# Row-tiled query and key projection with partial sums through spare weight space

A Trainium2 kernel in Tile, reviewed for correctness before it was run.

## The reference

~~~python
import numpy as np
import jax
import jax.numpy as jnp
def _softmax(x, axis=-1):
    return jax.nn.softmax(x, axis=axis)
def _gelu(x):
    return jax.nn.gelu(x, approximate=True)
def _silu(x):
    return jax.nn.silu(x)
def _sigmoid(x):
    return jax.nn.sigmoid(x)
def _layernorm(x, axis=-1, eps=1e-5):
    m = jnp.mean(x, axis=axis, keepdims=True)
    v = jnp.var(x, axis=axis, keepdims=True)
    return (x - m) / jnp.sqrt(v + eps)
def _scatter_add(tgt, idx, src, axis=0):
    return tgt.at[idx].add(src)
def _segment_sum(src, seg, n):
    return jax.ops.segment_sum(src, seg, n)
kernel_name = 'mk_conv_seq_d2_conv_nchw512_367a32'
def setup_inputs(seed: int = 0):
    np.random.seed(seed)
    _w = jnp.asarray
    def _rec_inputs():
        import jax
        import jax.numpy as jnp
        _gk = jax.random.key(seed)
        x = -0.0002928 + 1 * jax.random.normal(jax.random.fold_in(_gk, 1), (8, 512, 32, 32), jnp.float32)
        return x
    x = _rec_inputs()
    def _L0_conv_setup():
        import jax, jax.numpy as jnp
        import numpy as np
        NHEAD = 8
        GROUPS = 32
        EPS = 1e-05
        def group_norm(x, scale, bias):
            b, c, h, w = x.shape
            xg = x.reshape(b, GROUPS, c // GROUPS, h, w)
            mu = xg.mean(axis=(2, 3, 4), keepdims=True)
            var = xg.var(axis=(2, 3, 4), keepdims=True)
            xg = (xg - mu) * jax.lax.rsqrt(var + EPS)
            return xg.reshape(b, c, h, w) * scale[None, :, None, None] + bias[None, :, None, None]
        key = jax.random.key(seed)
        ks = jax.random.split(key, 3)
        B, C, H, W = (8, 512, 32, 32)
        s = 0.02
        return {'x': jax.random.normal(ks[0], (B, C, H, W), jnp.float32), 'gn1_scale': jnp.ones((C,), jnp.float32), 'gn1_bias': jnp.zeros((C,), jnp.float32), 'w_qkv': jax.random.normal(ks[1], (3 * C, C), jnp.float32) * s, 'b_qkv': jnp.zeros((3 * C,), jnp.float32), 'w_proj': jax.random.normal(ks[2], (C, C), jnp.float32) * s, 'b_proj': jnp.zeros((C,), jnp.float32), 'gn2_scale': jnp.ones((C,), jnp.float32), 'gn2_bias': jnp.zeros((C,), jnp.float32)}
    _L0_conv_all = _L0_conv_setup()
    _L0_conv_in = {k: v for k, v in _L0_conv_all.items() if k in ('gn1_scale', 'gn1_bias', 'w_qkv', 'b_qkv', 'w_proj', 'b_proj', 'gn2_scale', 'gn2_bias', )}
    del _L0_conv_all
    def _L1_conv_setup():
        import jax, jax.numpy as jnp
        import numpy as np
        def _weight_norm(v, g):
            return g[:, None] * v / jnp.linalg.norm(v, axis=1, keepdims=True)
        key = jax.random.key(seed)
        k0, k1, k2 = jax.random.split(key, 3)
        B, C, H, W = (4, 512, 64, 64)
        x = jax.random.normal(k0, (B, C, H, W), dtype=jnp.float32)
        v_qkv = jax.random.normal(k1, (3 * C, C), dtype=jnp.float32) * 0.02
        g_qkv = jnp.ones((3 * C,), dtype=jnp.float32)
        v_out = jax.random.normal(k2, (C, C), dtype=jnp.float32) * 0.02
        g_out = jnp.ones((C,), dtype=jnp.float32)
        return {'x': x, 'v_qkv': v_qkv, 'g_qkv': g_qkv, 'v_out': v_out, 'g_out': g_out}
    _L1_conv_all = _L1_conv_setup()
    _L1_conv_in = {k: v for k, v in _L1_conv_all.items() if k in ('v_qkv', 'g_qkv', 'v_out', 'g_out', )}
    del _L1_conv_all
    return {
        "x": x,
        "L0_conv_gn1_scale": _L0_conv_in["gn1_scale"],
        "L0_conv_gn1_bias": _L0_conv_in["gn1_bias"],
        "L0_conv_w_qkv": _L0_conv_in["w_qkv"],
        "L0_conv_b_qkv": _L0_conv_in["b_qkv"],
        "L0_conv_w_proj": _L0_conv_in["w_proj"],
        "L0_conv_b_proj": _L0_conv_in["b_proj"],
        "L0_conv_gn2_scale": _L0_conv_in["gn2_scale"],
        "L0_conv_gn2_bias": _L0_conv_in["gn2_bias"],
        "L1_conv_v_qkv": _L1_conv_in["v_qkv"],
        "L1_conv_g_qkv": _L1_conv_in["g_qkv"],
        "L1_conv_v_out": _L1_conv_in["v_out"],
        "L1_conv_g_out": _L1_conv_in["g_out"],
    }
def reference(x, L0_conv_gn1_scale, L0_conv_gn1_bias, L0_conv_w_qkv, L0_conv_b_qkv, L0_conv_w_proj, L0_conv_b_proj, L0_conv_gn2_scale, L0_conv_gn2_bias, L1_conv_v_qkv, L1_conv_g_qkv, L1_conv_v_out, L1_conv_g_out):
    import jax
    import jax.numpy as jnp
    def _L0_conv_ref(x, gn1_scale, gn1_bias, w_qkv, b_qkv, w_proj, b_proj, gn2_scale, gn2_bias):
        import jax, jax.numpy as jnp
        import numpy as np
        NHEAD = 8
        GROUPS = 32
        EPS = 1e-05
        def group_norm(x, scale, bias):
            b, c, h, w = x.shape
            xg = x.reshape(b, GROUPS, c // GROUPS, h, w)
            mu = xg.mean(axis=(2, 3, 4), keepdims=True)
            var = xg.var(axis=(2, 3, 4), keepdims=True)
            xg = (xg - mu) * jax.lax.rsqrt(var + EPS)
            return xg.reshape(b, c, h, w) * scale[None, :, None, None] + bias[None, :, None, None]
        b, c, h, w = x.shape
        n = h * w
        ch = c // NHEAD
        hn = group_norm(x, gn1_scale, gn1_bias)
        qkv = jnp.einsum('bchw,oc->bohw', hn, w_qkv) + b_qkv[None, :, None, None]
        qkv = qkv.reshape(b * NHEAD, 3 * ch, n)
        q, k, v = jnp.split(qkv, 3, axis=1)
        scale = ch ** (-0.25)
        wgt = jnp.einsum('bct,bcs->bts', q * scale, k * scale)
        wgt = jax.nn.softmax(wgt, axis=-1)
        a = jnp.einsum('bts,bcs->bct', wgt, v).reshape(b, c, h, w)
        out = jnp.einsum('bchw,oc->bohw', a, w_proj) + b_proj[None, :, None, None]
        out = group_norm(out, gn2_scale, gn2_bias)
        return x + out
    def _L1_conv_ref(x, v_qkv, g_qkv, v_out, g_out):
        import jax, jax.numpy as jnp
        import numpy as np
        def _weight_norm(v, g):
            return g[:, None] * v / jnp.linalg.norm(v, axis=1, keepdims=True)
        B, C, H, W = x.shape
        w_qkv = _weight_norm(v_qkv, g_qkv)
        w_out = _weight_norm(v_out, g_out)
        xt = x.reshape(B, C, H * W)
        qkv = jnp.einsum('oc,bcn->bon', w_qkv, xt)
        rms = jnp.sqrt(jnp.mean(jnp.square(qkv), axis=1, keepdims=True)) + 0.0001
        qkv = qkv / rms
        q, k, v = jnp.split(qkv, 3, axis=1)
        scores = jnp.einsum('bci,bcj->bij', q, k) * C ** (-0.5)
        attn = jax.nn.softmax(scores, axis=-1)
        h = jnp.einsum('bij,bcj->bci', attn, v)
        h = jnp.einsum('oc,bcn->bon', w_out, h).reshape(B, C, H, W)
        return (x + h) * 2.0 ** (-0.5)
    def _gn(v, G=32, eps=1e-5):
        B_, C_, H_, W_ = v.shape
        g = v.reshape(B_, G, C_ // G, H_, W_)
        m = jnp.mean(g, axis=(2, 3, 4), keepdims=True)
        s = jnp.var(g, axis=(2, 3, 4), keepdims=True)
        return ((g - m) / jnp.sqrt(s + eps)).reshape(v.shape)
    def _ln_c(v, eps=1e-6):
        m = jnp.mean(v, axis=1, keepdims=True)
        s = jnp.var(v, axis=1, keepdims=True)
        return (v - m) / jnp.sqrt(s + eps)
    def _ln_t(v, eps=1e-5):
        m = jnp.mean(v, axis=-1, keepdims=True)
        s = jnp.var(v, axis=-1, keepdims=True)
        return (v - m) / jnp.sqrt(s + eps)
    def _to_tokens(v):
        B_, C_, H_, W_ = v.shape
        return v.reshape(B_, C_, H_ * W_).transpose(0, 2, 1)
    def _from_tokens(t, like):
        B_, C_, H_, W_ = like.shape
        return t.transpose(0, 2, 1).reshape(B_, C_, H_, W_)
    x = _L0_conv_ref(x, L0_conv_gn1_scale, L0_conv_gn1_bias, L0_conv_w_qkv, L0_conv_b_qkv, L0_conv_w_proj, L0_conv_b_proj, L0_conv_gn2_scale, L0_conv_gn2_bias)
    x = _L1_conv_ref(x, L1_conv_v_qkv, L1_conv_g_qkv, L1_conv_v_out, L1_conv_g_out)
    return x
_drawn_inputs = setup_inputs
def setup_inputs(seed=0):
    import zlib
    import numpy as np
    out = dict(_drawn_inputs(seed))
    spreads = {'L0_conv_gn1_scale': (1.0, 0.6),
     'L0_conv_gn1_bias': (0.0, 0.1),
     'L0_conv_b_qkv': (0.0, 0.1),
     'L0_conv_b_proj': (0.0, 0.1),
     'L0_conv_gn2_scale': (1.0, 0.2),
     'L0_conv_gn2_bias': (0.0, 0.1),
     'L1_conv_g_qkv': (1.0, 0.2),
     'L1_conv_g_out': (1.0, 0.2)}
    factors = {}
    for name, (base, spread) in spreads.items():
        noise = np.random.default_rng([zlib.crc32(name.encode()), seed]).standard_normal(out[name].shape)
        drawn = base * np.exp(spread * noise) if base else spread * noise
        out[name] = jnp.asarray(drawn.astype(out[name].dtype))
    for name, factor in factors.items():
        out[name] = (out[name] * factor).astype(out[name].dtype)
    return out
~~~

## The kernel before

This version passed the check below.

~~~python
from contextlib import ExitStack
import concourse.bass as bass
import concourse.tile as tile
from concourse import mybir
from concourse.masks import make_identity
from concourse._compat import with_exitstack
F32 = mybir.dt.float32
I32 = mybir.dt.int32
AF = mybir.ActivationFunctionType
ALU = mybir.AluOpType
AX = mybir.AxisListType
P = 128
PSUM = bass.MemoryType.PSUM
DRAM = bass.MemoryType.DRAM
G1S, G1B, BQ, BK, BV, BP, G2S, G2B, GQKV, GOUT, NCOLS = 0, 4, 8, 12, 16, 20, 24, 28, 32, 44, 48
A11, A12, A22, S1, S2, S3, S4 = range(7)
class InOrder:
    def __init__(self, tc, engine):
        self._pin, self._engine = tc.keep_in_program_order, engine
    def __getattr__(self, name):
        call = getattr(self._engine, name)
        return lambda *args, **kw: self._pin(call(*args, **kw))
class Slots:
    def __init__(self, pool, tag, count):
        self.pool, self.free, self.held = pool, [f"{tag}{k}" for k in range(count)], {}
    def take(self, shape, name):
        t = self.pool.tile(shape, F32, tag=(tag := self.free.pop(0)), name=name)
        self.held[name] = tag
        return t
    def give(self, name):
        self.free.append(self.held.pop(name))
@with_exitstack
def attention_blocks_kernel(
    ctx: ExitStack,
    tc: tile.TileContext,
    x: bass.AP,
    gn1_scale: bass.AP,
    gn1_bias: bass.AP,
    w_qkv: bass.AP,
    b_qkv: bass.AP,
    w_proj: bass.AP,
    b_proj: bass.AP,
    gn2_scale: bass.AP,
    gn2_bias: bass.AP,
    v_qkv: bass.AP,
    g_qkv: bass.AP,
    v_out: bass.AP,
    g_out: bass.AP,
    out: bass.AP,
):
    nc = tc.nc
    B, C, H, W = x.shape
    N = H * W
    NH, D, GROUPS = 8, C // 8, 32
    CI, NT, HN = C // P, N // P, N // 2
    GS = C // GROUPS
    EPS = 1e-5
    QSCALE0 = D ** -0.5
    QSCALE1 = C ** -0.5
    xv = x.rearrange("b (ci p) h w -> b p ci (h w)", p=P)
    ov = out.rearrange("b (ci p) h w -> b p ci (h w)", p=P)
    const = ctx.enter_context(tc.tile_pool(name="const", bufs=1))
    slots = Slots(ctx.enter_context(tc.tile_pool(name="slots", bufs=1)), "s", 7)
    weights = ctx.enter_context(tc.tile_pool(name="weights", bufs=1))
    pair = ctx.enter_context(tc.tile_pool(name="pair", bufs=2))
    prob = ctx.enter_context(tc.tile_pool(name="prob", bufs=2))
    block = ctx.enter_context(tc.tile_pool(name="block", bufs=2))
    sum_pool = ctx.enter_context(tc.tile_pool(name="sums", bufs=2))
    small = ctx.enter_context(tc.tile_pool(name="small", bufs=3))
    dram = ctx.enter_context(tc.tile_pool(name="dram", bufs=1, space=DRAM))
    ps_s = ctx.enter_context(tc.tile_pool(name="ps_s", bufs=3, space=PSUM))
    ps_m = ctx.enter_context(tc.tile_pool(name="ps_m", bufs=2, space=PSUM))
    PE, VE, AC, PO, SY = (InOrder(tc, e) for e in (nc.tensor, nc.vector, nc.scalar, nc.gpsimd, nc.sync))
    def big(name, lead=CI):
        return slots.take([P, lead, CI * N // lead], name)
    def wide(name):
        return ps_s.tile([P, 2, HN], F32, tag="sc", name=name)
    def bank(name, n=HN):
        return ps_m.tile([P, n], F32, tag="mm", name=name)
    def matmuls(pm, terms):
        for k, (lhsT, rhs) in enumerate(terms):
            PE.matmul(pm, lhsT, rhs, start=(k == 0), stop=(k == len(terms) - 1))
            if k % 2:
                yield
    def run(pieces):
        for _ in pieces:
            pass
    w0v = w_qkv.rearrange("(j hh t d) c -> t hh d j c", hh=2, t=3, d=D)
    w0rows = {}
    x0 = big("hn_0")
    rows_kq, rows_vp = big("rows_kq", 2 * CI), big("rows_vp", 2 * CI)
    w0rows[1], w0rows[0] = rows_kq[:, :CI, :], rows_kq[:, CI:, :]
    w0rows[2], wprow = rows_vp[:, :CI, :], rows_vp[:, CI:, :]
    def load_w0(t):
        for hh in range(2):
            SY.dma_start(out=w0rows[t][hh * D : (hh + 1) * D], in_=w0v[t, hh])
    rows = const.tile([NCOLS, P], F32, name="rows")
    for r0, vec in (
        (G1S, gn1_scale), (G1B, gn1_bias), (BP, b_proj), (G2S, gn2_scale), (G2B, gn2_bias),
        (GQKV, g_qkv), (GOUT, g_out),
    ):
        n = vec.shape[0] // P
        AC.dma_start(out=rows[r0 : r0 + n, :], in_=vec.rearrange("(r p) -> r p", p=P))
    bv = b_qkv.rearrange("(j hh t d) -> t j hh d", hh=2, t=3, d=D)
    for t in range(3):
        for hh in range(2):
            AC.dma_start(out=rows[BQ + 4 * t : BQ + 4 * t + 4, hh * D : (hh + 1) * D], in_=bv[t, :, hh, :])
    def load_x(b, xt, ci):
        SY.dma_start(out=xt[:, ci, :], in_=xv[b, :, ci, :])
    for ci in range(CI):
        load_x(0, x0, ci)
    for t in (2, 1, 0):
        load_w0(t)
    qk_rows, vo_rows = big("w1_qk", 2 * CI), big("w1_vo", 2 * CI)
    v1v = v_qkv.rearrange("(t j p) c -> t p j c", t=3, p=P)
    SY.dma_start(out=qk_rows[:, :CI, :], in_=v1v[0])
    SY.dma_start(out=qk_rows[:, CI:, :], in_=v1v[1])
    SY.dma_start(out=vo_rows[:, :CI, :], in_=v1v[2])
    SY.dma_start(out=vo_rows[:, CI:, :], in_=v_out.rearrange("(j p) c -> p j c", p=P))
    SY.dma_start(out=wprow, in_=w_proj.rearrange("(j p) c -> p j c", p=P))
    ident = const.tile([P, P], F32, name="ident")
    make_identity(nc, ident)
    NG = P // GS
    member = const.tile([P, NG], F32, name="member")
    VE.tensor_reduce(member, ident.rearrange("p (g s) -> p g s", s=GS), AX.X, ALU.add)
    gavg = const.tile([P, NG, GS], F32, name="gavg")
    VE.memset(gavg, 1.0 / GS)
    for g in range(NG):
        VE.tensor_scalar(gavg[:, g, :], gavg[:, g, :], member[:, g : g + 1], None, ALU.mult)
    gavg = gavg.rearrange("p g s -> p (g s)")
    ones = const.tile([P, P], F32, name="ones")
    VE.memset(ones, 1.0)
    root2 = const.tile([P, P], F32, name="root2")
    VE.memset(root2, 2.0 ** 0.5)
    shift = const.tile([P, 1], F32, name="shift")
    VE.memset(shift, -16.0)
    cols = const.tile([P, NCOLS], F32, name="cols")
    bqs = const.tile([P, CI], F32, name="bqs")
    def col(base, i):
        return cols[:, base + i : base + i + 1]
    def rsqrt_steps(r, v, n, name):
        t = small.tile([P, 4 * CI], F32, tag="rs_t", name=f"rs_{name}")[:, :n]
        VE.tensor_scalar(r.bitcast(I32), v.bitcast(I32), -0.5, 1597463007.0, ALU.mult, ALU.add)
        for _ in range(3):
            VE.tensor_mul(t, r, v)
            VE.tensor_mul(t, t, r)
            VE.tensor_scalar(t, t, -0.5, 1.5, ALU.mult, ALU.add)
            VE.tensor_mul(r, r, t)
            yield
    def rsqrt(r, v, n, name):
        run(rsqrt_steps(r, v, n, name))
    CH = C // 2
    places = {
        "qk": ("qk", [P, 2, CI, C]), "score": ("qk", [P, 7, 2, CH]),
        "v": ("v", [P, CI, C]), "value": ("v", [P, 7, 2, CH]),
        "proj": ("p", [P, CI, C]), "gram": ("p", [P, CI, C]),
    }
    far = {name: dram.tile(shape, F32, tag=f"far_{name}", name=f"far_{name}") for name, (_, shape) in places.items()}
    near = {}
    def place(name, b):
        tag, shape = places[name]
        near[name] = weights.tile(shape, F32, tag=f"w_{tag}", name=f"{name}_{b}")
        return near[name]
    def fetch(name, b):
        SY.dma_start(out=place(name, b), in_=far[name])
    def turn(wrows, dst, k):
        for half in range(2):
            pt = ps_s.tile([P, 2, CI, P], F32, tag="sc", name=f"wT_{k}_{half}")
            for jj in range(2):
                for ci in range(CI):
                    PE.transpose(pt[:, jj, ci, :], wrows[:, 2 * half + jj, ci * P : (ci + 1) * P], ident)
            o = dst[:, :, 2 * half * P : 2 * (half + 1) * P].rearrange("p ci (jj o) -> p jj ci o", jj=2)
            for jj in range(2):
                if jj:
                    AC.copy(o[:, jj], pt[:, jj])
                else:
                    VE.tensor_copy(o[:, jj], pt[:, jj])
    def gn_stats(st, src, k):
        VE.bn_stats(st[:, k, :], src[:, k * HN : (k + 1) * HN])
    class GroupNorm:
        def __init__(self, mv, n, g0, b0, name):
            self.mv, self.n, self.g0, self.b0, self.name = mv, n, g0, b0, name
        def new(self, tag):
            return small.tile([P, CI], F32, tag=f"gn_{tag}", name=f"{tag}_{self.name}")[:, : self.n]
        def means(self):
            mv, n = self.mv, self.n
            pm = bank(f"pm_{self.name}")
            PE.matmul(pm[:, :n], gavg, mv[:, :, 0], start=True, stop=True)
            self.mean, self.d = self.new("mean"), self.new("d")
            VE.tensor_copy(self.mean, pm[:, :n])
            VE.tensor_sub(self.d, mv[:, :, 0], self.mean)
            VE.tensor_mul(self.d, self.d, self.d)
            VE.tensor_add(self.d, self.d, mv[:, :, 1])
        def coeff_steps(self):
            n = self.n
            pv = bank(f"pv_{self.name}")
            PE.matmul(pv[:, :n], gavg, self.d, start=True, stop=True)
            ve, self.a, self.c = self.new("ve"), self.new("a"), self.new("c")
            VE.tensor_scalar_add(ve, pv[:, :n], EPS)
            yield from rsqrt_steps(self.a, ve, n, self.name)
            VE.tensor_mul(self.a, self.a, cols[:, self.g0 : self.g0 + n])
            VE.tensor_mul(self.c, self.mean, self.a)
            VE.tensor_sub(self.c, cols[:, self.b0 : self.b0 + n], self.c)
        def coeffs(self):
            run(self.coeff_steps())
            return self.a, self.c
    class Norm1:
        def __init__(self, b, xt):
            self.b, self.xt = b, xt
            self.st = small.tile([P, CI, 2, 6], F32, tag="gn_st1", name=f"st1_{b}")
            self.mv = small.tile([P, CI, 2], F32, tag="gn_mv1", name=f"mv1_{b}")
            self.gn = GroupNorm(self.mv, CI, G1S, G1B, f"1_{b}")
        def stats(self, ci, k):
            gn_stats(self.st[:, ci], self.xt[:, ci, :], k)
        def means(self):
            for ci in range(CI):
                VE.bn_aggr(self.mv[:, ci, :], self.st[:, ci])
            self.gn.means()
        def apply(self, ci, engine):
            xs, a, c = self.xt[:, ci, :], self.gn.a[:, ci : ci + 1], self.gn.c[:, ci : ci + 1]
            if engine is AC:
                AC.activation(xs, xs, AF.Identity, bias=c, scale=a)
            else:
                engine.tensor_scalar(xs, xs, a, c, ALU.mult, ALU.add)
    RG, TG = 2, 2 * P
    NB = N // P
    STEPS, LAG = CI * NB, 5
    halves = (slice(0, D), slice(D, P))
    def project_qk(b, j, hn):
        qk = pair.tile([P, 2, N], F32, tag="qk", name=f"qk_{b}_{j}")
        kp = qk[:, 1, :].rearrange("p (be m) -> p be m", be=4)
        def pieces():
            for t in (1, 0):
                w = near["qk"][:, t]
                for th in range(2):
                    hs = slice(th * HN, (th + 1) * HN)
                    pm = bank(f"pqk_{b}_{j}_{t}_{th}")
                    run(matmuls(pm, [(w[:, ci, j * P : (j + 1) * P], hn[:, ci, hs]) for ci in range(CI)]))
                    if t == 0:
                        AC.activation(qk[:, 0, hs], pm, AF.Identity, bias=bqs[:, j : j + 1], scale=QSCALE0)
                    else:
                        AC.activation(
                            kp[:, :, th * P : (th + 1) * P],
                            pm.rearrange("p (m be) -> p be m", be=4),
                            AF.Identity,
                            bias=col(BK, j),
                        )
                    yield
        return qk, pieces()
    def project_v0(b, hn, v):
        for t2 in range(NT // 2):
            pm = wide(f"pv0_{b}_{t2}")
            for k in range(2):
                t = 2 * t2 + k
                run(matmuls(pm[:, k, :], [(hn[:, ci, t * P : (t + 1) * P], near["v"][:, ci, :]) for ci in range(CI)]))
                if k:
                    AC.copy(v[:, 2 * t2 : 2 * t2 + 2, :], pm)
                yield
    class Heads:
        def __init__(self, b, hn, v, qk):
            self.b, self.hn, self.v, self.a = b, hn, v, None
            self.qk = {0: qk}
            self.pT, self.ps, self.waiting = {}, None, None
        def scores(self, i):
            j, r = divmod(i, NB)
            qk = self.qk[j]
            self.ps = [ps_s.tile([P, N], F32, tag="sc", name=f"s0_{self.b}_{i}_{hh}") for hh in range(2)]
            for c in range(2):
                cs = slice(c * HN, (c + 1) * HN)
                for hh in range(2):
                    PE.matmul(
                        self.ps[hh][:, cs],
                        qk[halves[hh], 0, r * P : (r + 1) * P],
                        qk[halves[hh], 1, cs],
                        start=True,
                        stop=True,
                    )
        def softmax(self, i):
            p = prob.tile([P, 4, 2, N // 4], F32, tag="p", name=f"p0_{self.b}_{i}")
            tot = small.tile([P, 2], F32, tag="tot", name=f"tt0_{self.b}_{i}")
            for hh in range(2):
                ps = self.ps[hh]
                nmax = small.tile([P, 1], F32, tag=f"nmax{hh}", name=f"nm0_{self.b}_{i}_{hh}")
                VE.tensor_reduce(nmax, ps, AX.X, ALU.max, negate=True)
                AC.activation(
                    p[:, :, hh, :], ps.rearrange("p (be m) -> p be m", be=4), AF.Exp, bias=nmax, accum_out=tot[:, hh : hh + 1]
                )
            self.now = (i, p, tot)
        def turn(self):
            if self.waiting is None:
                return
            i, p = self.waiting
            self.waiting = None
            g, r = divmod(i, RG)
            if r == 0:
                self.pT[g] = slots.take([P, RG, 4, 2, NT, 32], f"pT_{self.b}_{g}")
            pb = block.tile([P, 4, 2, N // 4], F32, tag="pb", name=f"pb_{self.b}_{i}")
            VE.transpose(pb, p)
            for q in (0, 2, 1, 3):
                SY.dma_start(
                    out=self.pT[g][:, r, q].rearrange("p hh B j -> p (hh B j)"),
                    in_=pb[32 * q : 32 * q + 32].rearrange("p be hh m -> p be (hh m)"),
                )
        def scale(self):
            i, p, tot = self.now
            VE.reciprocal(tot, tot)
            for hh in range(2):
                PO.tensor_scalar(p[:, :, hh, :], p[:, :, hh, :], tot[:, hh : hh + 1], 1.0, ALU.mult, ALU.mult)
            self.waiting = (i, p)
        def values(self, g):
            j, t0 = g // (NB // RG), g % (NB // RG) * TG
            po = bank(f"po0_{self.b}_{g}", TG)
            if self.a is None:
                self.a = big(f"a_{self.b}")
            for s in range(NT):
                for hh in range(2):
                    ch = (2 * j + hh) * D
                    PE.matmul(
                        po[halves[hh], :],
                        self.v[:, s, ch : ch + D],
                        self.pT[g][:, :, :, hh, s, :],
                        start=(s == 0),
                        stop=(s == NT - 1),
                    )
            AC.activation(self.a[:, j, t0 : t0 + TG], po, AF.Identity, bias=col(BV, j))
            slots.give(f"pT_{self.b}_{g}")
            del self.pT[g]
        def step(self, i, fill=(), later=()):
            self.softmax(i)
            if i >= LAG and (i - LAG) % RG == 0:
                self.values((i - LAG) // RG)
            for f in fill:
                f()
            if i + 1 < STEPS:
                self.scores(i + 1)
            self.turn()
            self.scale()
            for f in later:
                f()
    def out_terms(a, j, th, cis):
        hs = slice(th * HN, (th + 1) * HN)
        return [(near["proj"][:, ci, j * P : (j + 1) * P], a[:, ci, hs]) for ci in cis]
    def project_out_half(b, h, o):
        for j in range(CI):
            for th in range(2):
                pm = bank(f"ph_{b}_{j}_{th}")
                run(matmuls(pm, out_terms(h.a, j, th, range(CI // 2))))
                AC.activation(o[:, j, th * HN : (th + 1) * HN], pm, AF.Identity, bias=col(BP, j))
            yield
    class OutBegun:
        def __init__(self, b, h):
            self.pm = {}
            for j in range(CI - 1):
                self.pm[j] = wide(f"pp_{b}_{j}")
                for th in range(2):
                    for lhsT, rhs in out_terms(h.a, j, th, [CI // 2]):
                        PE.matmul(self.pm[j][:, th, :], lhsT, rhs, start=True, stop=False)
    def finish_layer0(b, h, xt, v0, o=None, begun=None):
        half = o is not None
        if not half:
            o = big(f"o_{b}")
        def project_out(j, th, pm):
            terms = out_terms(h.a, j, th, range(CI // 2, CI) if half else range(CI))
            if half and j in begun.pm:
                PE.matmul(pm[:, th, :], *terms[1], start=False, stop=True)
            else:
                run(matmuls(pm[:, th, :], terms))
        norms = {}
        def norm(j):
            st = small.tile([P, 2, 6], F32, tag="gn_st2", name=f"st2_{b}_{j}")
            mv = small.tile([P, 1, 2], F32, tag="gn_mv2", name=f"mv2_{b}_{j}")
            for k in range(2):
                gn_stats(st, o[:, j, :], k)
            VE.bn_aggr(mv[:, 0, :], st)
            norms[j] = GroupNorm(mv, 1, G2S + j, G2B + j, f"2_{b}_{j}")
        def apply(j):
            a, c = norms[j].coeffs()
            AC.activation(o[:, j, :], o[:, j, :], AF.Identity, bias=c, scale=a)
        def add(j):
            VE.tensor_add(xt[:, j, :], xt[:, j, :], o[:, j, :])
        for j in range(CI):
            pm = begun.pm[j] if half and j in begun.pm else wide(f"pp_{b}_{j}")
            project_out(j, 0, pm)
            if j > 1:
                apply(j - 2)
            project_out(j, 1, pm)
            if j > 1:
                add(j - 2)
            if half:
                VE.tensor_add(o[:, j, :], o[:, j, :], pm.rearrange("p a f -> p (a f)"))
            else:
                AC.activation(o[:, j, :], pm.rearrange("p a f -> p (a f)"), AF.Identity, bias=col(BP, j))
            if j:
                norms[j - 1].means()
            norm(j)
        next(v0, None)
        apply(CI - 2)
        next(v0, None)
        fetch("gram", b)
        add(CI - 2)
        norms[CI - 1].means()
        next(v0, None)
        apply(CI - 1)
        add(CI - 1)
        run(v0)
        slots.give(f"a_{b}")
        slots.give(f"o_{b}")
    class Seven:
        half, drains = None, []
        def __init__(self, name, width, left, right, c, last, swap=False):
            self.name, self.width, self.left, self.right, self.swap = name, width, left, right, swap
            self.c, self.last = c, last
        def product(self, a, b, drain):
            first = Seven.half is None
            if first:
                tile_ = wide(f"p7_{self.name}_{b}")
                pm, Seven.half = tile_[:, 0], tile_[:, 1]
            else:
                pm, Seven.half = Seven.half, None
            pm = pm[:, : self.width]
            for h in range(2):
                l, r = self.left(a, h), self.right(b, h)
                if self.swap:
                    l, r = r, l
                PE.matmul(pm, l, r, start=(h == 0), stop=(h == 1))
            Seven.drains.append(lambda: drain(pm))
            if not first:
                Seven.drain()
        @staticmethod
        def drain():
            for f in Seven.drains:
                f()
            Seven.drains = []
        def steps(self):
            c, add, last = self.c, VE.tensor_add, self.last
            def c21(pm):
                add(c["21"], c["22"], pm)
                last("21")
            def both(pm):
                add(c["22"], c["22"], pm)
                last("22")
                add(c["12"], c["12"], pm)
            def c12(pm):
                add(c["12"], c["12"], pm)
                last("12")
            def c11(pm):
                add(c["11"], c["11"], pm)
                last("11")
            for a, b, drain in (
                (A11, "B11", lambda pm: AC.copy(c["11"], pm)),
                (S2, "T2", lambda pm: add(c["12"], c["11"], pm)),
                (S3, "T3", lambda pm: add(c["22"], c["12"], pm)),
                (A22, "T4", c21),
                (S1, "T1", both),
                (S4, "B22", c12),
                (A12, "B21", c11),
            ):
                self.product(a, b, drain)
                yield
    class Layer1:
        def __init__(self, b, xt):
            self.b, self.xt = b, xt
            self.t12, self.t34 = (block.tile([P, 2, 2, HN], F32, tag="pb", name=f"t{k}_{b}") for k in (12, 34))
            self.e, self.sums = {}, {}
        def right(self, cols):
            first, second = cols, slice(HN + cols.start, HN + cols.stop)
            def operand(name, h):
                if name[0] == "B":
                    return self.xt[:, 2 * (name[1] == "2") + h, second if name[2] == "2" else first]
                tile_, k = {"T1": (self.t12, 0), "T2": (self.t12, 1), "T3": (self.t34, 0), "T4": (self.t34, 1)}[name]
                return tile_[:, k, h, cols]
            return operand
        def sum_x(self, j):
            xt, t12, t34 = self.xt, self.t12, self.t34
            m, (t1, t2) = j % 2, (slice(0, HN), slice(HN, N))
            if j < 2:
                VE.tensor_sub(t12[:, 0, m], xt[:, m, t2], xt[:, m, t1])
            else:
                VE.tensor_sub(t12[:, 1, m], xt[:, j, t2], t12[:, 0, m])
                VE.tensor_sub(t34[:, 0, m], xt[:, j, t2], xt[:, m, t2])
                VE.tensor_sub(t34[:, 1, m], xt[:, j, t1], t12[:, 1, m])
        def project(self):
            b, xt = self.b, self.xt
            v = self.v = big(f"v1_{b}", NT)
            xy = prob.tile([P, 2, N], F32, tag="p", name=f"xy_{b}")
            acc, part = xy[:, 0, :], xy[:, 1, :]
            for cj in range(CI):
                py = wide(f"py_{b}_{cj}")
                for th in range(2):
                    hs = slice(th * HN, (th + 1) * HN)
                    run(matmuls(py[:, th, :], [(near["gram"][:, ci, cj * P : (cj + 1) * P], xt[:, ci, hs]) for ci in range(cj + 1)]))
                self.sum_x(cj)
                VE.tensor_mul(part if cj else acc, py.rearrange("p a f -> p (a f)"), xt[:, cj, :])
                if cj:
                    VE.tensor_add(acc, acc, part)
            if b + 1 < B:
                fetch("proj", b + 1)
            ss = ps_m.tile([P, NT, 2], F32, tag="mm", name=f"ss_{b}")
            rinv = self.rinv = small.tile([P, NT], F32, tag="rinv", name=f"rinv_{b}")
            ms = small.tile([P, NT], F32, tag="ms", name=f"ms_{b}")
            rrow = part
            waiting = []
            def square_sums():
                for t in range(NT):
                    PE.matmul(ss[:, t, :], acc[:, t * P : (t + 1) * P], ones[:, :2], start=True, stop=True)
                VE.tensor_scalar(ms, ss[:, :, 0], 1.0 / (3 * C), 0.0, ALU.mult, ALU.max)
                rsqrt(rinv, ms, NT, f"r_{b}")
                VE.tensor_mul(rinv, rinv, ms)
                VE.tensor_scalar_add(rinv, rinv, 1e-4)
                VE.reciprocal(rinv, rinv)
            def broadcast():
                pr = ps_s.tile([P, NT, P], F32, tag="sc", name=f"pr_{b}")
                for t in range(NT):
                    PE.matmul(pr[:, t, :], rinv[:, t : t + 1].to_broadcast([P, P]), ident, start=True, stop=True)
                AC.copy(rrow, pr.rearrange("p a c -> p (a c)"))
                for f in waiting:
                    f()
                waiting.clear()
                self.rrow = rrow
            self.rrow = None
            u = self.u = big(f"u_{b}")
            e = self.e = [None, None]
            halves_ = (slice(0, HN), slice(HN, N))
            def score_unit(m):
                w = near["score"]
                c = {f"{i + 1}{th + 1}": u[:, m + 2 * i, halves_[th]] for i in range(2) for th in range(2)}
                def last(which):
                    def scale(to=c[which], by=rrow[:, halves_[int(which[1]) - 1]]):
                        PO.tensor_mul(to, to, by)
                    if self.rrow is None:
                        waiting.append(scale)
                    else:
                        scale()
                return Seven(
                    f"u_{b}_{m}", HN,
                    lambda k, h: w[:, k, h, m * P : (m + 1) * P], self.right(slice(0, HN)), c, last,
                )
            def value_unit(m):
                w = near["value"]
                c = {f"{i + 1}{th + 1}": v[:, m + 4 * th, i * CH : (i + 1) * CH] for i in range(2) for th in range(2)}
                def last(which):
                    if which[0] == "1":
                        t = m + 4 * (which == "12")
                        AC.activation(v[:, t, :], v[:, t, :], AF.Copy, scale=rinv[:, t : t + 1])
                return Seven(
                    f"v_{b}_{m}", CH,
                    lambda k, h: w[:, k, h, :], self.right(slice(m * P, (m + 1) * P)), c, last, swap=True,
                )
            def sum_u():
                s12 = prob.tile([P, 2, 2, HN], F32, tag="p", name=f"s12_{b}")
                s34 = prob.tile([P, 2, 2, HN], F32, tag="p", name=f"s34_{b}")
                q1, q2 = halves_
                VE.tensor_add(s12[:, 0], u[:, :2, q2], u[:, 2:, q2])
                VE.tensor_sub(s12[:, 1], s12[:, 0], u[:, :2, q1])
                VE.tensor_sub(s34[:, 0], u[:, :2, q1], u[:, :2, q2])
                VE.tensor_sub(s34[:, 1], u[:, 2:, q1], s12[:, 1])
                self.s12, self.s34 = s12, s34
                for th in range(2):
                    e[th] = big(f"e_{b}_{th}", NT)
                    self.sums[th] = sum_pool.tile([P, HN], F32, tag="esum", name=f"esum_{b}_{th}")
            def weight_unit(m):
                def left(k, h):
                    if k in (A11, A12, A22):
                        return u[:, 2 * (k != A11) + h, halves_[k == A22]]
                    return {S1: self.s12[:, 0], S2: self.s12[:, 1], S3: self.s34[:, 0], S4: self.s34[:, 1]}[k][:, h, :]
                c = {f"{th + 1}{i + 1}": e[th][:, m + 4 * i, :] for i in range(2) for th in range(2)}
                def last(which):
                    th, t = int(which[0]) - 1, m + 4 * (int(which[1]) - 1)
                    et, esum = c[which], self.sums[th]
                    AC.activation(et, et, AF.Exp, bias=shift, scale=rinv[:, t : t + 1])
                    done[th].append(et)
                    if len(done[th]) == 2:
                        PO.tensor_add(esum, *done[th])
                    elif len(done[th]) > 2:
                        PO.tensor_add(esum, esum, et)
                return Seven(f"e_{b}_{m}", HN, left, self.right(slice(m * P, (m + 1) * P)), c, last, swap=True)
            done = ([], [])
            for m in range(2):
                for k, _ in enumerate(score_unit(m).steps()):
                    if (m, k) == (0, 2):
                        square_sums()
                    elif (m, k) == (1, 0):
                        broadcast()
            if b + 1 < B:
                fetch("qk", b + 1)
            for m in range(4):
                run(value_unit(m).steps())
                if m == 1:
                    sum_u()
            if b + 1 < B:
                fetch("v", b + 1)
            for m in range(4):
                run(weight_unit(m).steps())
            Seven.drain()
            Seven.half = None
            slots.give(f"u_{b}")
        def total(self, th):
            pe = ps_s.tile([P, HN], F32, tag="sc", name=f"pe_{self.b}_{th}")
            PE.matmul(pe, root2, self.sums[th], start=True, stop=True)
            VE.reciprocal(self.sums[th], pe)
        def products(self, th, c):
            self.po = bank(f"po1_{self.b}_{th}_{c}")
            e = self.e[th]
            run(matmuls(self.po, [(self.v[:, t, c * P : (c + 1) * P], e[:, t, :]) for t in (0, 4, 1, 5, 2, 6, 7, 3)]))
        def keep(self, th, c):
            hs = slice(th * HN, (th + 1) * HN)
            VE.tensor_mul(self.po, self.po, self.sums[th])
            VE.scalar_tensor_tensor(self.xt[:, c, hs], self.xt[:, c, hs], 2.0 ** -0.5, self.po, ALU.mult, ALU.add)
            if th == 1:
                SY.dma_start(out=ov[self.b, :, c, :], in_=self.xt[:, c, :])
    place("qk", 0)
    place("v", 0)
    def turn_w0(t, name):
        near_t, far_t = (near["v"], far["v"]) if t == 2 else (near["qk"][:, t], far["qk"][:, t])
        turn(w0rows[t], near_t, name)
        SY.dma_start(out=far_t, in_=near_t)
    norm1 = Norm1(0, x0)
    for ci in range(CI):
        for k in range(2):
            norm1.stats(ci, k)
    pcol = bank("pcol", NCOLS)
    PE.transpose(pcol, rows, ident[:NCOLS, :NCOLS])
    VE.tensor_copy(cols, pcol)
    VE.tensor_scalar_mul(bqs, cols[:, BQ : BQ + CI], QSCALE0)
    norm1.means()
    norm1.gn.coeffs()
    for ci in range(CI):
        norm1.apply(ci, AC if ci % 2 else VE)
    turn_w0(2, "v")
    v0_0 = big("v0_0", NT)
    v0 = project_v0(0, x0, v0_0)
    for _ in range(NT // 2):
        next(v0)
    turn_w0(1, "k")
    turn_w0(0, "q")
    wrows = [qk_rows[:, j, :] for j in range(2 * CI)] + [vo_rows[:, j, :] for j in range(2 * CI)]
    nrm = [small.tile([P, 2 * CI], F32, tag="wn_n", name=f"wn_{k}") for k in range(2)]
    ss = [small.tile([P, 2 * CI], F32, tag="wn_ss", name=f"wss_{k}") for k in range(2)]
    def norm_rows(k):
        rsqrt(nrm[k], ss[k], 2 * CI, f"w1_{k}")
        VE.tensor_mul(nrm[k], nrm[k], cols[:, GQKV + 8 * k : GQKV + 8 * (k + 1)])
        for i in range(2 * CI):
            wrow = wrows[2 * CI * k + i]
            VE.tensor_scalar(wrow, wrow, nrm[k][:, i : i + 1], None, ALU.mult)
    qk0, todo = project_qk(0, 0, x0)
    for k in range(CI):
        next(todo)
        for i in range(CI * k, CI * (k + 1)):
            sq = prob.tile([P, C], F32, tag="p", name=f"w1_{i}")
            AC.activation(sq, wrows[i], AF.Square, accum_out=ss[i // 8][:, i % 8 : i % 8 + 1])
        if k % 2:
            norm_rows(k // 2)
    def prep_layer1():
        slots.give("rows_kq")
        woT = rows_vp[:, :CI, :]
        done1 = big("done1", 2 * CI)
        score, value = done1[:, :CI, :], done1[:, CI:, :]
        wq, wk, wv, wo = (wrows[k * CI : (k + 1) * CI] for k in range(4))
        def product(left, right, ci, c0, name):
            pm = bank(f"{name}_{ci}")
            run(matmuls(pm[:, c0:], [(l[:, ci * P : (ci + 1) * P], r[:, c0:]) for l, r in zip(left, right)]))
            return pm
        for ci in range(CI):
            VE.tensor_scalar_mul(score[:, ci, :], product(wq, wk, ci, 0, "pA"), QSCALE1)
        turn(vo_rows[:, CI:, :], woT, "o")
        for ci in range(CI):
            AC.copy(value[:, ci, :], product(wv, [woT[:, o, :] for o in range(CI)], ci, 0, "pB"))
        for k, (name, w) in enumerate((("score", score), ("value", value))):
            pool, tag = ((block, "pb"), (prob, "p"))[k]
            s7 = [pool.tile([P, 4, 2, CH], F32, tag=tag, name=f"{name}7_{i}") for i in range(2)]
            q = [[w[:, 2 * j : 2 * j + 2, i * CH : (i + 1) * CH] for j in range(2)] for i in range(2)]
            op = [s7[i // 4][:, i % 4] for i in range(7)]
            VE.tensor_add(op[S1], q[1][0], q[1][1])
            VE.tensor_sub(op[S2], op[S1], q[0][0])
            VE.tensor_sub(op[S3], q[0][0], q[1][0])
            VE.tensor_sub(op[S4], q[0][1], op[S2])
            for i, part in ((A11, q[0][0]), (A12, q[0][1]), (A22, q[1][1])):
                PO.tensor_copy(op[i], part)
            SY.dma_start(out=far[name][:, :4], in_=s7[0])
            SY.dma_start(out=far[name][:, 4:], in_=s7[1][:, :3])
        done2 = big("done2", 2 * CI)
        gram, proj = done2[:, :CI, :], done2[:, CI:, :]
        VE.memset(gram, 0.0)
        for ci in range(CI):
            c0 = ci * P
            pg = product(wrows[: 3 * CI], wrows[: 3 * CI], ci, c0, "pG")
            VE.tensor_copy(gram[:, ci, c0 : c0 + P], pg[:, c0 : c0 + P])
            if c0 + P < C:
                VE.tensor_scalar_mul(gram[:, ci, c0 + P :], pg[:, c0 + P :], 2.0)
        turn(wprow, proj, "p")
        SY.dma_start(out=far["gram"], in_=gram)
        SY.dma_start(out=far["proj"], in_=proj)
        for name in ("w1_qk", "w1_vo", "rows_vp", "done1", "done2"):
            slots.give(name)
        fetch("proj", 0)
    prep_layer1()
    heads = Heads(0, x0, v0_0, qk0)
    fills = [[lambda: next(v0)] for _ in range(CI)]
    laters = [[] for _ in range(CI)]
    heads.scores(0)
    for b in range(B):
        hn, more = heads.hn, b + 1 < B
        todo = iter(())
        for i in range(STEPS):
            j, r = divmod(i, NB)
            fill = [lambda: next(todo, None)] if (i - LAG) % RG else []
            later = []
            if i < CI:
                fill, later = fills[i] + fill, laters[i]
            if r == 0:
                if j + 1 < CI:
                    heads.qk[j + 1], todo = project_qk(b, j + 1, hn)
                elif more:
                    qk_next, todo = project_qk(b + 1, 0, hn_next)
                if j + 1 == CI:
                    slots.give(f"hn_{b}")
                    if not more:
                        o_last = big(f"o_{b}")
                        todo = project_out_half(b, heads, o_last)
            if more:
                if i == LAG:
                    hn_next = big(f"hn_{b + 1}")
                    norm1 = Norm1(b + 1, hn_next)
                if LAG <= i < LAG + CI:
                    later.append(lambda: load_x(b + 1, hn_next, i - LAG))
                k = i - LAG - 2
                if 0 <= k < 2 * CI:
                    later.append(lambda: norm1.stats(k // 2, k % 2))
                elif k == 2 * CI:
                    later.append(norm1.means)
                elif k == 2 * CI + 1:
                    coeffs = norm1.gn.coeff_steps()
                    later.append(lambda: next(coeffs))
                elif 1 < k - 2 * CI < 5:
                    later.append(lambda: next(coeffs, None))
                elif 0 <= k - 2 * CI - 5 < CI:
                    later.append(lambda: norm1.apply(k - 2 * CI - 5, PO))
            if i == STEPS - NB + 1:
                xt = big(f"x_{b}")
            if 0 <= i - (STEPS - NB + 1) < CI:
                later.append(lambda: load_x(b, xt, i - (STEPS - NB + 1)))
            heads.step(i, fill, later)
        v0 = iter(())
        if more:
            v0_next = big(f"v0_{b + 1}", NT)
            v0 = project_v0(b + 1, hn_next, v0_next)
        next(v0, None)
        heads.values(STEPS // RG - 2)
        heads.turn()
        fetch("score", b)
        for _ in range(3):
            next(v0, None)
        begun = None if more else OutBegun(b, heads)
        heads.values(STEPS // RG - 1)
        slots.give(f"v0_{b}")
        finish_layer0(b, heads, xt, v0, *(() if more else (o_last, begun)))
        fetch("value", b)
        one = Layer1(b, xt)
        one.project()
        for c in range(CI):
            one.products(0, c)
            if c == 0:
                one.total(0)
            one.keep(0, c)
            if c == 1:
                one.total(1)
        slots.give(f"e_{b}_0")
        if more:
            heads = Heads(b + 1, hn_next, v0_next, qk_next)
            heads.scores(0)
            fills = [[lambda c=c: one.products(1, c)] for c in range(CI)]
            laters = [[lambda c=c: one.keep(1, c)] for c in range(CI)]
            def done(b=b):
                for name in (f"v1_{b}", f"e_{b}_1", f"x_{b}"):
                    slots.give(name)
            laters[CI - 1].append(done)
        else:
            for c in range(CI):
                one.products(1, c)
                one.keep(1, c)
_INS = [
    "x",
    "L0_conv_gn1_scale", "L0_conv_gn1_bias", "L0_conv_w_qkv", "L0_conv_b_qkv", "L0_conv_w_proj", "L0_conv_b_proj",
    "L0_conv_gn2_scale", "L0_conv_gn2_bias",
    "L1_conv_v_qkv", "L1_conv_g_qkv", "L1_conv_v_out", "L1_conv_g_out",
]
_OUTS = [((8, 512, 32, 32), "float32")]
def kernel(**inputs):
    import numpy as _np
    import concourse.bacc as _bacc
    import concourse.tile as _tile
    from concourse import mybir as _mybir
    from concourse.bass_utils import run_bass_kernel_spmd as _run
    nc = _bacc.Bacc("TRN2", target_bir_lowering=False, num_devices=1)
    arrays, args = {}, []
    for name in _INS:
        a = _np.ascontiguousarray(inputs[name])
        arrays[f"in_{name}_dram"] = a
        args.append(nc.dram_tensor(f"in_{name}_dram", a.shape, _mybir.dt.from_np(a.dtype), kind="ExternalInput").ap())
    for i, (shape, dtype) in enumerate(_OUTS):
        dt = _mybir.dt.from_np(_np.dtype(dtype))
        args.append(nc.dram_tensor(f"out_{i}_dram", shape, dt, kind="ExternalOutput").ap())
    with _tile.TileContext(nc) as tc:
        attention_blocks_kernel(tc, *args)
    r = _run(nc, [arrays], core_ids=[0])
    got = tuple(r.results[0][f"out_{i}_dram"] for i in range(len(_OUTS)))
    return got[0]
~~~

## The change

The query and key projections that fill the softmax steps are recast as K=64 matmuls on the two row halves of the PE array, the tiling that `scores` already uses. Two row tiles can then run side by side into two PSUM banks, and the weight load of one can hide behind the other. Each piece covers both halves of N for two of the four channel chunks. The first pair's sum is drained into `qk`; the second is drained into the unused tail of the `w_v` slot and added on GpSimd late in the same step. Four pieces per head pair remain, so the fill schedule is unchanged.

~~~diff
--- before.py
+++ after.py
@@ -151,16 +151,23 @@
         run(rsqrt_steps(r, v, n, name))
     CH = C // 2
     places = {
         "qk": ("qk", [P, 2, CI, C]), "score": ("qk", [P, 7, 2, CH]),
-        "v": ("v", [P, CI, C]), "value": ("v", [P, 7, 2, CH]),
+        "v": ("v", [P, 7, 2, CH]), "value": ("v", [P, 7, 2, CH]),
         "proj": ("p", [P, CI, C]), "gram": ("p", [P, CI, C]),
     }
-    far = {name: dram.tile(shape, F32, tag=f"far_{name}", name=f"far_{name}") for name, (_, shape) in places.items()}
+    far = {
+        name: dram.tile([P, CI, C] if name == "v" else shape, F32, tag=f"far_{name}", name=f"far_{name}")
+        for name, (_, shape) in places.items()
+    }
     near = {}
     def place(name, b):
         tag, shape = places[name]
         near[name] = weights.tile(shape, F32, tag=f"w_{tag}", name=f"{name}_{b}")
+        if name == "v":
+            flat = near[name].rearrange("p k h c -> p (k h c)")
+            near["v#"] = flat[:, CI * C :]
+            near[name] = flat[:, : CI * C].rearrange("p (ci c) -> p ci c", ci=CI)
         return near[name]
     def fetch(name, b):
         SY.dma_start(out=place(name, b), in_=far[name])
     def turn(wrows, dst, k):
@@ -245,8 +252,47 @@
                             AF.Identity,
                             bias=col(BK, j),
                         )
                     yield
+        return qk, pieces()
+    def project_rows(b, j, hn):
+        qk = pair.tile([P, 2, N], F32, tag="qk", name=f"qk_{b}_{j}")
+        spare = near["v#"]
+        def order(ap, t):
+            return ap.rearrange("p (m be) -> p be m", be=4) if t else ap.rearrange("p (be m) -> p be m", be=4)
+        def pieces():
+            for t in (1, 0):
+                w = near["qk"][:, t]
+                to = [
+                    qk[:, 1, :].rearrange("p (be m) -> p be m", be=4)[:, :, th * P : (th + 1) * P] if t
+                    else order(qk[:, 0, th * HN : (th + 1) * HN], 0)
+                    for th in range(2)
+                ]
+                scale = 1.0 if t else QSCALE0
+                bias = col(BK, j) if t else bqs[:, j : j + 1]
+                for kh in range(2):
+                    pms = [bank(f"pqk_{b}_{j}_{t}_{kh}_{th}") for th in range(2)]
+                    for c in range(2):
+                        ci = 2 * kh + c
+                        for swap in range(2):
+                            for r in range(2):
+                                th = r ^ swap
+                                PE.matmul(
+                                    pms[th],
+                                    w[halves[r], ci, j * P : (j + 1) * P],
+                                    hn[halves[r], ci, th * HN : (th + 1) * HN],
+                                    start=(c == 0 and swap == 0),
+                                    stop=(c == 1 and swap == 1),
+                                )
+                    adds = []
+                    for th in range(2):
+                        if kh == 0:
+                            AC.activation(to[th], order(pms[th], t), AF.Identity, bias=bias, scale=scale)
+                        else:
+                            more_ = spare[:, th * HN : (th + 1) * HN].rearrange("p (be m) -> p be m", be=4)
+                            AC.activation(more_, order(pms[th], t), AF.Copy, scale=scale)
+                            adds.append((to[th], more_))
+                    yield lambda adds=adds: [PO.tensor_add(a, a, m) for a, m in adds]
         return qk, pieces()
     def project_v0(b, hn, v):
         for t2 in range(NT // 2):
             pm = wide(f"pv0_{b}_{t2}")
@@ -702,22 +748,24 @@
         hn, more = heads.hn, b + 1 < B
         todo = iter(())
         for i in range(STEPS):
             j, r = divmod(i, NB)
-            fill = [lambda: next(todo, None)] if (i - LAG) % RG else []
+            due = []
+            fill = [lambda: due.append(next(todo, None))] if (i - LAG) % RG else []
             later = []
             if i < CI:
                 fill, later = fills[i] + fill, laters[i]
             if r == 0:
                 if j + 1 < CI:
-                    heads.qk[j + 1], todo = project_qk(b, j + 1, hn)
+                    heads.qk[j + 1], todo = project_rows(b, j + 1, hn)
                 elif more:
-                    qk_next, todo = project_qk(b + 1, 0, hn_next)
+                    qk_next, todo = project_rows(b + 1, 0, hn_next)
                 if j + 1 == CI:
                     slots.give(f"hn_{b}")
                     if not more:
                         o_last = big(f"o_{b}")
                         todo = project_out_half(b, heads, o_last)
+            later.append(lambda: [f() for f in due if f])
             if more:
                 if i == LAG:
                     hn_next = big(f"hn_{b + 1}")
                     norm1 = Norm1(b + 1, hn_next)
~~~

## The check

The check is the build for the chip, then a run in the instruction-level simulator with its race detector on. The run must end, and the outputs must be finite and agree with the reference within bounds. The ways it can end:

A. it passes
B. a data race: two accesses to the same memory (SBUF, PSUM or DRAM) that nothing orders, a PSUM bank conflict among them
C. a semaphore race: a wait that different increments can meet, or an increment or clear that is not ordered with a wait and can change what the wait sees
D. deadlock or hang: instructions wait on each other for ever, whether the build finds the cycle, the simulator stops, or the run times out
E. NaN or inf turns up in an output or on the way
F. wrong values: finite, but they differ from the reference by more than the check allows
G. a read of memory that was never written or still holds another tile's data, or an access out of bounds
H. the build refuses the kernel: no space, an operand or instruction that the hardware rules do not allow, or a check of the builder such as low-precision accumulation
I. the chip stops the program with an error

## The review, before the run

**PSUM groups.** In one piece the writes run (r0,th0), (r1,th1), (r0,th1), (r1,th0), then again for c=1. `start=(c == 0 and swap == 0)` fires once per bank and `stop=(c == 1 and swap == 1)` once per bank. Each bank receives four K=64 products, and the two `kh` passes cover `ci` 0,1 and 2,3. Each `[P, 512]` fp32 tile is exactly one bank, so neither start clears the other bank's bits.

**Row tiles on one bank.** (r1,th1) is followed at once by (r0,th1). The Trainium skill's PSUM page says writes from different row tiles into one bank and quadrant can collide if they overlap in time. `swap` separates the pair that is meant to overlap, but not this hand-over. Matmuls start and complete in program order on one engine, so a detector that trusts PE order sees an ordered accumulation. One that models row-tile overlap could object. `scores` is no precedent, because there each row half keeps its own banks.

**Slots of tag "mm" (bufs=2).** A piece now needs both slots at once.
- For b ≥ 1, steps 0 and 2 run `one.products(1, c)` first. Its `po` is held until `keep(1, c)`, which comes later in the same step.
- Three tiles therefore want two slots, and the first write of `pms[1]` waits for a `keep` emitted after it.
- VE reaches that `keep` through two `tensor_reduce`, a possible `transpose` and `reciprocal`. These need `scores(i)` (already issued), the exps (ahead of the piece on AC) and the previous step's PO scaling.
- None of them needs the stalled matmul or `scores(i+1)`. PE stalls but no cycle forms, provided `keep_in_program_order` binds each engine separately.
- `values` on odd steps is freed by its AC activation.

**Piece count.** Fill runs on even i, so steps 8j, 8j+2, 8j+4 and 8j+6 take exactly the four yields. The last add is emitted in `later` of step 8j+6. `scores(8j+8)` is issued in step 8j+7, after it. `qk_next` finishes in step 30, before the next batch's `scores(0)`.

**Closures.** `due`, `todo` and `later` are late-bound but run within their own iteration. `project_out_half` yields None, which `if f` filters out. A kh=0 piece returns an empty add list.

**Spare space.** The tile has 7·2·256 = 3584 floats, `v` uses 2048, and the tail has 1536, of which 1024 are used.
- AC writes `more_` before PO reads it, so nothing stale or unwritten is read.
- Reuse for t=0 is an ordinary WAR that Tile tracks.
- `spare` is taken from `v_b`, which stays in place until `fetch("value", b)`. That fetch must wait for every accessor, the PO adds included.
- The `w_v` slot was already this large because of `value`, so SBUF does not grow. `far["v"]` keeps `[P, CI, C]`, which matches the view that `place` returns.

**Layout.** For t=1, `to[th]`, `order(pms[th], 1)` and `more_` are all `[P,4,128]` in (be, m) order, as in the old path. For t=0 all are contiguous.

**Numerics.** The bias is added once, in kh=0, and the scale is applied in both passes. Everything stays fp32.

**Legality.** K=64 operands at partitions 0 and 64 already occur in `scores`. GpSimd touches only SBUF. `AF.Copy` with a scale is already used.

**qk rotation (bufs=2).** The first write of `qk[j+1]` comes in step 8j. The last read of `qk[j-1]` is `scores(8j-1)`, issued in step 8j-2.

Least trusted: the mixed row-tile accumulation in `pms[th]`, then the forward slot wait at steps 0 and 2. Neither yields a definite fault on reading.

A 63%, B 14%, C 1%, D 11%, E 1%, F 3%, G 2%, H 4%, I 1%

Forecast: A

## The result

The version failed with a data race.

~~~text
PsumBankConflict: PSUM bank conflict (core 0): PE WRITE(pqk_0_1_1_0_1_605) and the earlier PE WRITE(pqk_0_1_1_0_1_605) both use PSUM bank 6, partitions 0-31, and nothing orders them: the earlier instruction is PE instruction #205 and engine PE is only synchronized with PE instructions through #195. PSUM collision: two Tensor Engine matmuls from different row tiles (stationary operands at SBUF partitions 64 and 0, tiling mode 64x128) write the same PSUM bank quadrant (partitions 0-127 and 0-127) without ordering. The PE array runs different row tiles of one tiling mode concurrently; on trn2 this is NRT error 1004 (PSUM_COLLISION) at 4 or more fp32 columns per matmul and silently wrong sums at 1-2 columns. Order the two with a semaphore wait, or put them on different banks. (neuron-cc's scheduler fences such pairs, in a pass concourse does not run; Tile serializes the accesses to each PSUM bank.)
Prior Instruction I-607 :  PE Matmult out=[dt.float32@pqk_0_1_1_0_1_605_set:[[512, 128], [1, 512]]] in=[dt.float32@hn_0_87_set+262656:[[4096, 64], [1, 512]], dt.float32@qk_0_152_set+264320:[[4096, 64], [1, 128]]] start_tensor_calc=True stop_tensor_calc=False tile_size=(64, 128) tile_position=(64, 0) 
Current Instruction I-608 :  PE Matmult out=[dt.float32@pqk_0_1_1_0_1_605_set:[[512, 128], [1, 512]]] in=[dt.float32@hn_0_87_set+512:[[4096, 64], [1, 512]], dt.float32@qk_0_152_set+2176:[[4096, 64], [1, 128]]] start_tensor_calc=False stop_tensor_calc=False tile_size=(64, 128) tile_position=(0, 0) 
~~~

## The repair

A later version passed the same check. Against the failing version:

~~~diff
--- before.py
+++ after.py
@@ -256,42 +256,33 @@
         return qk, pieces()
     def project_rows(b, j, hn):
         qk = pair.tile([P, 2, N], F32, tag="qk", name=f"qk_{b}_{j}")
+        kp = qk[:, 1, :].rearrange("p (be m) -> p be m", be=4)
         spare = near["v#"]
-        def order(ap, t):
-            return ap.rearrange("p (m be) -> p be m", be=4) if t else ap.rearrange("p (be m) -> p be m", be=4)
         def pieces():
             for t in (1, 0):
                 w = near["qk"][:, t]
-                to = [
-                    qk[:, 1, :].rearrange("p (be m) -> p be m", be=4)[:, :, th * P : (th + 1) * P] if t
-                    else order(qk[:, 0, th * HN : (th + 1) * HN], 0)
-                    for th in range(2)
-                ]
                 scale = 1.0 if t else QSCALE0
                 bias = col(BK, j) if t else bqs[:, j : j + 1]
-                for kh in range(2):
-                    pms = [bank(f"pqk_{b}_{j}_{t}_{kh}_{th}") for th in range(2)]
-                    for c in range(2):
-                        ci = 2 * kh + c
-                        for swap in range(2):
-                            for r in range(2):
-                                th = r ^ swap
-                                PE.matmul(
-                                    pms[th],
-                                    w[halves[r], ci, j * P : (j + 1) * P],
-                                    hn[halves[r], ci, th * HN : (th + 1) * HN],
-                                    start=(c == 0 and swap == 0),
-                                    stop=(c == 1 and swap == 1),
-                                )
-                    adds = []
-                    for th in range(2):
-                        if kh == 0:
-                            AC.activation(to[th], order(pms[th], t), AF.Identity, bias=bias, scale=scale)
-                        else:
-                            more_ = spare[:, th * HN : (th + 1) * HN].rearrange("p (be m) -> p be m", be=4)
-                            AC.activation(more_, order(pms[th], t), AF.Copy, scale=scale)
-                            adds.append((to[th], more_))
-                    yield lambda adds=adds: [PO.tensor_add(a, a, m) for a, m in adds]
+                for th in range(2):
+                    hs = slice(th * HN, (th + 1) * HN)
+                    pms = [bank(f"pqk_{b}_{j}_{t}_{th}_{r}") for r in range(2)]
+                    for ci in range(CI):
+                        for r in range(2):
+                            PE.matmul(
+                                pms[r],
+                                w[halves[r], ci, j * P : (j + 1) * P],
+                                hn[halves[r], ci, hs],
+                                start=(ci == 0),
+                                stop=(ci == CI - 1),
+                            )
+                    to, rest = qk[:, 0, hs], spare[:, hs]
+                    if t:
+                        to = kp[:, :, th * P : (th + 1) * P]
+                        rest = rest.rearrange("p (be m) -> p be m", be=4)
+                        pms = [pm.rearrange("p (m be) -> p be m", be=4) for pm in pms]
+                    AC.activation(to, pms[0], AF.Identity, bias=bias, scale=scale)
+                    AC.activation(rest, pms[1], AF.Copy, scale=scale)
+                    yield lambda to=to, rest=rest: PO.tensor_add(to, to, rest)
         return qk, pieces()
     def project_v0(b, hn, v):
         for t2 in range(NT // 2):
~~~

## Why

**Where it happens.** The tile name `pqk_0_1_1_0_1` follows `f"pqk_{b}_{j}_{t}_{kh}_{th}"`, so b=0, j=1, t=1, kh=0, th=1. This is the first piece of the first `project_rows` generator. Head pair 0 of batch 0 still goes through `project_qk`. The generator is made at step 0, and `(0 - 5) % 2` is 1, so step 0's `fill` takes this piece.

**The order of the writes.** For one `c`, the loops over `swap` and `r` with `th = r ^ swap` issue:

1. r=0, th=0
2. r=1, th=1
3. r=0, th=1
4. r=1, th=0

Matmuls 2 and 3 are neighbours. They write the same bank, `pms[1]`, from opposite row halves of the array.

The operands confirm that these are I-607 and I-608. The moving operand of I-607 starts at 262656 = 64·4096 + 512, which is partition 64, `ci` 0, th=1. Its weights start at 264320 = 64·4096 + 2048 + 128, which is row half 1, t=1, j=1. I-608 has the same offsets without the 64 rows: 512 and 2176. I-607 carries `start_tensor_calc=True`, which is `c == 0 and swap == 0`. I-608 does not, which fits swap=1. The tile positions are (64, 0) and (0, 0).

**Why nothing orders them.** The array runs different row tiles of one mode concurrently, which is the gain the rewrite seeks. `swap` was meant to give each concurrent pair two banks, and it does so for matmuls 1–2 and 3–4. It also makes each hand-over, from 2 to 3, a change of row tile on an unchanged bank. Over the two values of `c`, eight matmuls have three such hand-overs: 2 to 3, 4 to 5 and 6 to 7.

Program order is no fence here. The Trainium skill, "TensorE: Matmul & The Clock Gate", has matmuls on different row tiles start about 4 ns apart and overlap, while starts and ends keep their order. The only listed order is `engine PE is only synchronized with PE instructions through #195`, and the earlier write is #205.

**The repair.** The decisive lines are these:

- `pms = [bank(f"pqk_{b}_{j}_{t}_{th}_{r}") for r in range(2)]`
- `PE.matmul(pms[r], ...)`, with `th` moved outside and all of `ci` inside.

A bank now belongs to one row half for its whole accumulation. Neighbouring matmuls alternate row tiles and also alternate banks, as in `scores`. The two partial sums are now split by row half instead of by pair of channel chunks. They meet outside PSUM, through the bias drain of `pms[0]`, the `AF.Copy` drain of `pms[1]` into `spare`, and `PO.tensor_add(to, to, rest)`. The concurrency stays and the shared bank is gone, so this is a cure and does not merely silence the check.

The changed start and stop flags, the drain of one `th` per piece and the add after every piece follow from that split. Replacing `order`, the `to` list and `adds` with `kp`, `to` and `rest` is tidying. The spare space, `far["v"]`, `due` and the `later` entry that runs the add are untouched by the repair and had no part in the fault.

**Not settled.** The tool message says that Tile serializes the accesses to each PSUM bank, yet the run shows no wait between these two. Nothing shown tells why. The run stops at the first pair, so the other hand-overs are counted from the code only. Using one bank per `th` with a semaphore wait at each hand-over is the tool's other suggestion; no run of it is shown.

## On a chip

Yes, it would do harm: the Trainium skill, "PSUM — Partial Sum Buffer", reports that writes from different row tiles of one tiling mode into one bank and quadrant raise error 1004 on trn2 at four or more fp32 columns per matmul, and these matmuls write 512. This rests on that page and on the tool message, which says the same; no chip run of this kernel is shown.

## The review in hindsight

The review named the cause and chose another letter. It wrote that "(r1,th1) is followed at once by (r0,th1)", which is exactly the reported pair. It cited the rule against it, saw that `scores` was no precedent, and called `pms[th]` the least trusted place. Then it gave B 14% and forecast A.

The step that went wrong is the weight given to "Matmuls start and complete in program order on one engine, so a detector that trusts PE order sees an ordered accumulation." The review added that a detector that models row-tile overlap could object, but it did not say that ordered starts and ends leave room for overlap. Two matmuls can start in order, end in order and still overlap, and on different row tiles they can. That overlap is the reason for splitting `w[halves[r], ...]` and `hn[halves[r], ...]` at all.

It also let the matter turn on how the detector might be built, although the rule it had just cited is a measured chip error. The code writes no wait between the two `PE.matmul` calls, and `InOrder` only pins program order. Writing out the (r, th) list for both values of `c` shows three neighbouring changes of row tile on one bank in every piece. With the rule in hand, that points to B unless Tile adds a wait at each hand-over, which nothing in the code shows.

The closing line "Neither yields a definite fault on reading" was therefore too mild for the first of its two items. The remaining sections concern lines that the failing run does not contradict.

## What to carry to other kernels

When a matmul is split into row tiles (K below 128, operands at different start partitions), list the issue order as pairs of row tile and PSUM bank, and look at every hand-over as well as the pairs meant to overlap. Two different row tiles of one tiling mode must not write one bank and quadrant without a wait or an explicit drain between them, even on one engine in program order and even inside one accumulation group. Give each row tile its own bank for its whole accumulation and add the partial sums after PSUM has been drained.
